# A change to a kernel

A Trainium2 kernel in raw Bass. Each change is traced through the code before it is run; then its result is given, and at the end why.

## The inputs

The reference program's inputs, by name, type and shape:

~~~text
x: float32 [16, 256, 128]
ctx_768: float32 [16, 64, 96]
L0_xattn_Wq: float32 [128, 512]
L0_xattn_Wk: float32 [96, 512]
L0_xattn_Wv: float32 [96, 512]
L0_xattn_Wout: float32 [512, 128]
L0_xattn_bout: float32 [128]
L0_ffn_W_router: float32 [128, 8]
L0_ffn_W_gate: float32 [8, 128, 256]
L0_ffn_b_gate: float32 [8, 256]
L0_ffn_W_up: float32 [8, 128, 256]
L0_ffn_b_up: float32 [8, 256]
L0_ffn_W_out: float32 [8, 256, 128]
L0_ffn_b_out: float32 [8, 128]
~~~

## The kernel

This version passes the check below. Parts that the changes do not touch are left out, as marked.

~~~python
from contextlib import ExitStack
import concourse.bass as bass
from concourse import mybir
F32 = mybir.dt.float32
F32R = mybir.dt.float32r
U32 = mybir.dt.uint32
ALU = mybir.AluOpType
ACT = mybir.ActivationFunctionType
AX_X = mybir.AxisListType.X
P = 128
EPS = 1e-5
NORM_EPS = 1e-8
def xattn_moe_kernel(nc, x, ctx_in, Wq, Wk, Wv, Wout, bout, Wr, Wg, bg, Wu, bu, Wo, bo, out):
    NB, SEQ, D = x.shape
    _, J, CD = ctx_in.shape
    INNER = Wq.shape[1]
    DH = 64
    H = INNER // DH
    HP = H // 2
    E, _, M = Wg.shape
    MC = M // P
    TOK = 512
    KT = TOK // P
    BT = TOK // SEQ
    NT = NB * SEQ // TOK
    CH = E * MC
    HB = H // 2
    SCALE = DH ** -0.5
    LAG = 3
    WB_PARTS = ((0, 1), (1, 4), (4, 8))
    NHB = 4
    PAIR = 2 * BT * J
# ... lines 33 to 35 left out
    ctxT_dram = [nc.dram_tensor(f"ctxT_{n}_scratch", (CD, (NT + 1) * BT * J), F32, kind="Internal").ap() for n in ("hi", "lo")]
    w_dram = nc.dram_tensor("expert_weights_scratch", (E, TOK), F32, kind="Internal").ap()
    with ExitStack() as stack:
        def sb(name, shape, dt=F32):
            return stack.enter_context(nc.sbuf_tensor(name, shape, dt))
        def sem(name):
            return stack.enter_context(nc.semaphore(name))
# ... lines 43 to 112 left out
        wst = sb("wst", [P, KT, 4 * E])
        wT = sb("wT", [4 * E, TOK])
        wT_r = sb("wT_r", [4 * E, TOK], F32R)
        wb = sb("wb", [P, E, TOK])
        ffn_tmp = sb("ffn_tmp", [P, 6, TOK])
        h_hi = sb("h_hi", [P, NHB, TOK], F32R)
        h_lo = sb("h_lo", [P, NHB, TOK], F32R)
        yT_sb = sb("yT_sb", [P, TOK])
        y_out = sb("y_out", [P, KT, D])
        def gate_sb(c):
            return ffn_tmp[:, c % 2, :]
        def gw_sb(c):
            return ffn_tmp[:, 2 + c % 2, :]
        def h_sb(c):
            return ffn_tmp[:, 4 + c % 2, :]
        def bank(name):
            return stack.enter_context(nc.psum_tensor(name, [P, 512], F32))
# ... lines 130 to 133 left out
        S_ps = bank("S_ps")
        O_ps = bank("O_ps")
        names = (
            "x_loaded wq_loaded wk_loaded wv_loaded wout_loaded ctx_loaded small_loaded ffn_w_loaded bo_loaded ident_ready prep_T wqT_read wkT_read wvT_read "
# ... lines 138 to 142 left out
            "ot_ready ot_read ott_ready x1_ready ln2_stats ln2_pow ln2_rstd xn2_ready "
            "x2T_ready x2T_hi x2T_lo router_ready route_step w_steps logits_ready route_exp w_ready wT_ready wT_done "
            "w_saved wb_loaded0 wb_loaded1 wb_loaded2 "
            "gate_ready gate_done gw_done up_ready h_done h_hi_done h_lo_done down_done "
            "y_read yT_ready y_added y_stored"
        ).split()
        S = {n: sem(n) for n in names}
        def wait(eng, name, value):
            if not isinstance(value, int) or value > 0:
                eng.wait_ge(S[name], value)
        def live(t):
            return t is not None and (not isinstance(t, int) or 0 <= t < NT)
        def first(t):
            return isinstance(t, int) and t == 0
        def prologue(t):
            return isinstance(t, int) and t < 2
        def ahead(t):
            return t if isinstance(t, int) else t % NT
        def walk(eng, step):
            for half, c in PROLOGUE:
                if half == 0:
                    step(-2, c, 0)
                elif half == 1:
                    step(-1, c, 1, early_on=False)
                else:
                    step(-1, c, 1, main_on=False)
            for c in range(5):
                step(0, c, 0)
            with eng.Fori(0, NT // 2 - 1) as pair:
                T = pair * 2
                for c in range(5, CH):
                    step(T, c, 0)
                for c in range(CH):
                    step(T + 1, c, 1)
                for c in range(5):
                    step(T + 2, c, 0)
            for c in range(5, CH):
                step(NT - 2, c, 0)
            for c in range(CH):
                step(NT - 1, c, 1)
            for c in range(5):
                step(NT, c, 0)
        PROLOGUE = ((0, 8), (0, 9), (2, 3), (0, 10), (0, 11), (0, 12), (0, 13), (0, 14), (0, 15), (1, 0), (2, 4), (1, 1), (2, 7), (1, 2), (1, 3), (1, 4), (1, 5), (1, 6), (2, 8), (1, 7), (2, 9), (1, 8), (2, 10), (1, 9), (1, 10), (1, 11), (2, 11), (1, 12), (2, 12), (1, 13), (2, 13), (1, 14), (2, 14), (1, 15), (2, 15))
        def as_f32(ap):
            return ap.bitcast(F32)
        def folded(n):
            return (S_ps, O_ps, gate_ps[0], gate_ps[1])[n][0:CD, :].rearrange("p (q d) -> p q d", d=D)
        def a_bank(tile, q):
            return ((O_ps, S_ps, up_ps[0], up_ps[1]) if prologue(tile) else (O_ps, S_ps) * 2)[q]
        def xT_bank(tile):
            return up_ps[1] if prologue(tile) and not first(tile) else T_ps
        def s_bank(tile, k):
            return up_ps[0] if prologue(tile) and k % 2 else S_ps
        def b_bank(tile, q):
            return gate_ps[q] if prologue(tile) else O_ps
        def pT_bank(tile, k):
            return T_ps if k % 2 == 0 else y_ps if first(tile) else O_ps
        def ot_bank(tile, b):
            return up_ps[0] if first(tile) and b == 1 else O_ps
        block = stack.enter_context(nc.Block())
        @block.sync
        def _(sp):
            sp.dma_start(probs[:, 0, :, :].rearrange("p h j -> p (h j)"), Wq).then_inc(S["wq_loaded"], 16)
            sp.dma_start(probs[0:CD, 1, :, :].rearrange("p h j -> p (h j)"), Wk).then_inc(S["wk_loaded"], 16)
            sp.dma_start(x1[:, :, :, :].rearrange("p a k d -> p (a k d)")[:, 0:8 * CD].rearrange("p (s c) -> p s c", c=CD),
                         ctx_in.rearrange("b j c -> (b j) c").rearrange("(s p) c -> p s c", p=P)
                         ).then_inc(S["ctx_loaded"], 16)
            sp.dma_start(x_raw[:, 0, :, :], x_t[0]).then_inc(S["x_loaded"], 16)
            sp.dma_start(probs[0:CD, 2, :, :].rearrange("p h j -> p (h j)"), Wv).then_inc(S["wv_loaded"], 16)
            sp.dma_start(probs[:, 3, :, :].rearrange("p h j -> p (h j)").rearrange("p (s d) -> p s d", d=D),
                         Wout.rearrange("(s p) d -> p s d", p=P)).then_inc(S["wout_loaded"], 16)
# ... lines 214 to 234 left out
            def step(T, c, odd, main_on=True, early_on=True):
                y_of, main, early = T - 1, T + 1 if main_on else None, T + 2 if early_on else None
                def index(t):
                    return t if isinstance(t, int) else sp.snap(t)
                if c == 4 and live(y_of):
                    at = index(y_of)
                    sp.wait_ge(S["y_added"], y_of + 1)
                    sp.dma_start(out_t[at], y_out[:, :, :]).then_inc(S["y_stored"], 16)
                if c == 7 and live(main) and live(T + 3):
                    at = index(ahead(T + 3))
                    sp.wait_ge(S["x1_ready"], main * 2 + 2)
                    sp.dma_start(x_raw[:, 1 - odd, :, :], x_t[at]).then_inc(S["x_loaded"], 16)
                if c in (8, 10) and live(early):
                    q = (c - 8) // 2
                    sp.wait_ge(S["b_lo_done"], early * 2 + q + 1)
                    wait(sp, "ot_ready", early * 2)
                    for b in range(BT):
                        for par in range(2):
                            for src, dst in ((bs_hi, b_hi), (bs_lo, b_lo)):
                                sp.dma_start(
                                    as_f32(dst[par * J:(par + 1) * J, b, 2 * q:2 * q + 2, :]),
                                    as_f32(src[b * J:(b + 1) * J, 4 * q:4 * q + 4, :]).rearrange(
                                        "p (n r) d -> p n r d", r=2)[:, :, par, :]).then_inc(S["b_moved"], 16)
                if c == 11 and live(early) and live(T + 3) and odd:
                    at = index(ahead(T + 3) * (BT * J))
                    sp.wait_ge(S["b_ready"], early * 2 + 2)
                    cols = slice(at, at + PAIR) if isinstance(T, int) else bass.ds(at, PAIR)
                    sp.dma_start(as_f32(ctxc_hi[:, :]), ctxT_dram[0][:, cols]).then_inc(S["ctxc_loaded"], 16)
                    sp.dma_start(as_f32(ctxc_lo[:, :]), ctxT_dram[1][:, cols]).then_inc(S["ctxc_loaded"], 16)
                if c == 14 and live(main):
                    sp.wait_ge(S["wT_done"], main * 2 + 1)
                    sp.dma_start(w_dram, wT[3 * E:4 * E, :]).then_inc(S["w_saved"], 16)
                    sp.wait_ge(S["w_saved"], main * 16 + 16)
                    if isinstance(main, int) and main == 0:
                        sp.wait_ge(S["w_lo_ready"], 2)
                    for n, (e0, e1) in enumerate(WB_PARTS):
                        if e1 == E:
                            wait(sp, "gw_done", T * CH + CH)
                        sp.dma_start(wb[:, e0:e1, :], w_dram[e0:e1, :].partition_broadcast(P)
                                     ).then_inc(S[f"wb_loaded{n}"], 16)
# ... lines 275 to 279 left out
        def _(pe):
            def mm3(o, w_h, w_l, m_h, m_l, start=True, stop=True):
                nc.tensor.matmul(o, w_h, m_h, start=start, stop=False)
                nc.tensor.matmul(o, w_h, m_l, start=False, stop=False)
                return nc.tensor.matmul(o, w_l, m_h, start=False, stop=stop)
# ... lines 285 to 299 left out
            for par in range(2):
                r = par * DH
                for q in range(HP):
                    last = nc.tensor.matmul((S_ps, O_ps)[par][0:CD, q * D:(q + 1) * D],
                                            ot_sb[r:r + DH, q * CD:(q + 1) * CD], wqT[r:r + DH, q * P:(q + 1) * P],
                                            start=True, stop=True)
# ... lines 306 to 319 left out
            def a_piece(early, q, ps):
                for i in range(2):
                    h = 2 * q + i
                    last = mm3(ps[:, i * PAIR:(i + 1) * PAIR], m_hi[:, h, :], m_lo[:, h, :], ctxc_hi[:, :], ctxc_lo[:, :])
                last.then_inc(S["a_ready"], 1)
            def xn_T(early):
                pe.wait_ge(S["xn_ready"], early + 1)
                for k in range(KT):
                    last = nc.tensor.transpose(xT_bank(early)[:, k * P:(k + 1) * P], xn[:, k, :], ident[:, :])
                last.then_inc(S["xT_ready"], 1)
# ... lines 330 to 351 left out
            def b_piece(early, odd_tile, q):
                w = slice(odd_tile * P, odd_tile * P + P)
                mm3(b_bank(early, q)[:, :], ctxc_hi[:, w], ctxc_lo[:, w],
                    n_hi[:, 4 * q:4 * q + 4, :].rearrange("p h d -> p (h d)"),
                    n_lo[:, 4 * q:4 * q + 4, :].rearrange("p h d -> p (h d)")).then_inc(S["b_ready"], 1)
            def scores(early, odd_tile, k):
                b = odd_tile * BT + k // 2
                w = slice(k * P, k * P + P)
                mm3(s_bank(early, k)[:, :], xnT_hi[:, w], xnT_lo[:, w], a_hi[:, b, :, :].rearrange("p h j -> p (h j)"),
                    a_lo[:, b, :, :].rearrange("p h j -> p (h j)")).then_inc(S["s_ready"], 1)
            def probs_T(a, k):
                pe.wait_ge(S["norm_done"], a * KT + k + 1)
                for q in range(HP):
                    last = nc.tensor.transpose(pT_bank(a, k)[:, q * P:(q + 1) * P],
                                               probs[:, k, 2 * q:2 * q + 2, :].rearrange("p h j -> p (h j)"),
                                               ident[:, :])
                last.then_inc(S["pT_ready"], 1)
            def attn_out(a, b):
                w = slice(b * SEQ, (b + 1) * SEQ)
                for q in range(HP):
                    last = mm3(ot_bank(a, b)[:, w], b_hi[:, b, q, :], b_lo[:, b, q, :], pT_hi[:, q, w], pT_lo[:, q, w],
                               start=(q == 0), stop=(q == HP - 1))
                last.then_inc(S["ot_ready"], 1)
            def step(T, c, odd, main_on=True, early_on=True):
                y_of, main, early = T - 1, T + 1 if main_on else None, T + 2 if early_on else None
                if live(T):
                    n = T * CH + c
# ... lines 379 to 381 left out
                    if c == 0 and isinstance(T, int) and T == 0:
                        pe.wait_ge(S["w_lo_ready"], 3)
                        pe.wait_ge(S["w_hi_ready"], 3)
                    wait(pe, "gate_done", n - 1)
                    mm3(gate_ps[c % 2][:, :], wg_hi[:, c, :], wg_lo[:, c, :], rhs_h, rhs_l).then_inc(S["gate_ready"], 1)
                    wait(pe, "h_done", n - 1)
                    mm3(up_ps[c % 2][:, :], wu_hi[:, c, :], wu_lo[:, c, :], rhs_h, rhs_l).then_inc(S["up_ready"], 1)
                t, d = (T, c - LAG) if c >= LAG else (T - 1, c - LAG + CH)
                if live(t):
                    if d == 0:
                        wait(pe, "y_read", t)
                        pe.wait_ge(S["wT_done"], t * 2 + 2)
                        if isinstance(t, int) and t == 0:
                            pe.wait_ge(S["bo_ready"], 32)
                            pe.wait_ge(S["prep_ctx_lo"], 2)
                        nc.tensor.matmul(y_ps[:, :], bo_hhl[:, :], wT_r[0:3 * E, :], start=True, stop=False)
                    pe.wait_ge(S["h_lo_done"], t * CH + d + 1)
                    mm3(y_ps[:, :], wo_hi[:, d, :], wo_lo[:, d, :], h_hi[:, d % NHB, :], h_lo[:, d % NHB, :],
                        start=False, stop=(d == CH - 1)).then_inc(S["down_done"], 1)
                if live(early):
                    if c in (5, 6) and not odd:
                        if c == 5:
                            pe.wait_ge(S["ctxc_loaded"], early * 16)
                            pe.wait_ge(S["ot_read"], early * 2)
                            pe.wait_ge(S["s_sub"], early * KT)
                        else:
                            pe.wait_ge(S["a_lo_done"], early * 2 + 2)
                        for q in (2 * (c - 5), 2 * (c - 5) + 1):
                            a_piece(early, q, a_bank(early, q))
                    if c == 7:
                        if not prologue(early):
                            pe.wait_ge(S["x1_ready"], early * 2)
                        xn_T(early)
                    if 8 <= c < 8 + KT:
                        k = c - 8
                        if k == 0:
                            pe.wait_ge(S["xT_lo"], early + 1)
                            pe.wait_ge(S["a_lo_done"], early * 2 + 4 if not odd else early * 2 + 2)
                        elif not prologue(early):
                            pe.wait_ge(S["s_sub"], early * KT + k)
                        elif k > 1:
                            pe.wait_ge(S["s_sub"], early * KT + k - 1)
                        scores(early, odd, k)
                    if c in (8, 10):
                        q = (c - 8) // 2
                        if prologue(early):
                            pe.wait_ge(S["prep_fold_lo"], 4)
                            wait(pe, "b_lo_done", early * 2)
                        elif q == 0:
                            wait(pe, "ot_read", early * 2)
                        else:
                            pe.wait_ge(S["b_lo_done"], early * 2 + 1)
                        b_piece(early, odd, q)
                if live(main):
                    if c == 0:
                        wait(pe, "wT_done", main * 2)
                        probs_T(main, 1)
                        pe.wait_ge(S["pT_lo_done"], main * KT + 1)
                        probs_T(main, 2)
                    if c == 1:
                        pe.wait_ge(S["pT_lo_done"], main * KT + 2)
                        probs_T(main, 3)
                if live(main):
                    if c == 2:
                        pe.wait_ge(S["b_moved"], main * 256 + 256)
                        pe.wait_ge(S["pT_lo_done"], main * KT + (2 if first(main) else 4))
                        attn_out(main, 0)
                    if c == 4:
                        pe.wait_ge(S["pT_lo_done"], main * KT + 4)
                        if not first(main):
                            pe.wait_ge(S["ot_read"], main * 2 + 1)
                        attn_out(main, 1)
# ... lines 454 to 460 left out
                if live(main):
# ... lines 462 to 479 left out
                    if c == 11:
# ... lines 481 to 485 left out
                        for k in range(KT):
                            w = slice(k * P, k * P + P)
                            o = O_ps[:, 2 * E * k:2 * E * (k + 1)]
                            nc.tensor.matmul(o, xn2T_hi[:, 1 - odd, w], wr_hl[:, :, :].rearrange("p a e -> p (a e)"),
                                             start=True, stop=False)
# ... lines 491 to 493 left out
                    if c == 14:
                        pe.wait_ge(S["w_ready"], main + 1)
                        for k in range(KT):
                            last = nc.tensor.transpose(O_ps[0:4 * E, k * P:(k + 1) * P], wst[:, k, :], ident[:, :])
                        last.then_inc(S["wT_ready"], 1)
                if c == 15 and live(early):
                    if first(early):
                        pe.wait_ge(S["bgu_ready"], 1)
                        pe.wait_ge(S["prep_ctx_lo"], 2)
# ... lines 503 to 505 left out
        def _(act):
            copy = nc.scalar.copy
            act.wait_ge(S["prep_T"], 1)
            copy(y_out[:, :, :].rearrange("p k d -> p (k d)"), gate_ps[0][:, :]).then_inc(S["wqT_read"], 1)
            def fold_hi(n):
                act.wait_ge(S["prep_fold"], n + 1)
                dst = (m_hi, m_hi, n_hi, n_hi)[n][:, :, :].rearrange("p (q r) d -> p r q d", r=2)[:, n % 2, :, :]
                nc.scalar.mul(dst, folded(n), SCALE if n < 2 else 1.0).then_inc(S["prep_fold_hi"], 1)
            def xn_apply(early, odd):
                act.wait_ge(S["ln1_rstd"], early + 1)
                act.wait_ge(S["x_loaded"], early * 16 + 16)
                for k in range(KT):
                    last = nc.scalar.activation(xn[:, k, :], x_raw[:, odd, k, :], ACT.Identity,
                                                bias=nmr[:, k:k + 1], scale=rstd[:, k:k + 1])
                last.then_inc(S["xn_ready"], 1)
            def a_hi_part(early, q):
                act.wait_ge(S["a_ready"], early * 2 + q + 1)
                copy(a_hi[:, :, 2 * q:2 * q + 2, :].rearrange("p b h j -> p h b j"),
                     a_bank(early, q)[:, :].rearrange("p (h b j) -> p h b j", h=2, j=J)).then_inc(S["a_hi_done"], 1)
            def xT_hi_part(early):
                act.wait_ge(S["xT_ready"], early + 1)
                copy(xnT_hi[:, :], xT_bank(early)[:, :]).then_inc(S["xT_hi"], 1)
            fold_hi(0)
            fold_hi(1)
            act.wait_ge(S["prep_ctx_T"], 1)
            copy(ctxc_hi[:, :], up_ps[1][0:CD, 0:PAIR])
            copy(ctxT_hi[:, 0:512], up_ps[1][0:CD, :]).then_inc(S["prep_ctx_hi"], 1)
            xn_apply(0, 0)
            act.wait_ge(S["prep_T"], 3)
            copy(yT_sb[:, 0:HP * CD], up_ps[0][:, 0:HP * CD]).then_inc(S["wvT_read"], 1)
            for q in range(4):
                a_hi_part(0, q)
            xT_hi_part(0)
            act.wait_ge(S["prep_ctx_T"], 2)
            copy(ctxT_hi[:, 512:1024], y_ps[0:CD, :]).then_inc(S["prep_ctx_hi"], 1)
            fold_hi(2)
            fold_hi(3)
            act.wait_ge(S["bgu_T"], 1)
            copy(bgu[:, :, :].rearrange("p a c -> p (a c)"), T_ps[:, 0:2 * CH]).then_inc(S["bgu_ready"], 1)
            act.wait_ge(S["small_loaded"], 64)
            copy(wr_hl[:, 0, :], wr_raw[:, :]).then_inc(S["wr_hi_ready"], 1)
            act.wait_ge(S["bo_loaded"], 48)
            copy(bo_hi[:, :], bo_raw[:, :]).then_inc(S["bo_hi_ready"], 1)
            def hidden_hi(T, c):
                t, d = (T, c - 1) if c >= 1 else (T - 1, CH - 1)
                if live(t):
                    act.wait_ge(S["h_done"], t * CH + d + 1)
                    wait(act, "down_done", t * CH + d - NHB + 1)
                    copy(h_hi[:, d % NHB, :], h_sb(d)).then_inc(S["h_hi_done"], 1)
            def step(T, c, odd, main_on=True, early_on=True):
                y_of, main, early = T - 1, T + 1 if main_on else None, T + 2 if early_on else None
                if c == 3 and live(y_of):
                    act.wait_ge(S["down_done"], y_of * CH + CH)
                    copy(yT_sb[:, :], y_ps[:, :]).then_inc(S["y_read"], 1)
                if live(T):
                    n = T * CH + c
                    act.wait_ge(S["gate_ready"], n + 1)
                    wait(act, "gw_done", n - 1)
                    nc.scalar.activation(gate_sb(c), gate_ps[c % 2][:, :], ACT.Silu, bias=bgu[:, 0, c:c + 1]
                                         ).then_inc(S["gate_done"], 1)
                if c == 12:
                    for i in range(2):
                        if live(early):
                            act.wait_ge(S["s_sub"], early * KT + 2 * i + 2)
                            nc.scalar.activation(probs[:, 2 * i:2 * i + 2, :, :], probs[:, 2 * i:2 * i + 2, :, :],
                                                 ACT.Exp).then_inc(S["exp_done"], 1)
                        if live(main) and i == 0:
                            act.wait_ge(S["logits_ready"], main + 1)
                            nc.scalar.activation(lg_e[:, :, :], lg_d[:, :, :], ACT.Exp).then_inc(S["route_exp"], 1)
                        if i == 0:
                            hidden_hi(T, c)
                elif c != 1:
                    hidden_hi(T, c)
                if first(early) and c in (9, 10, 12):
                    if c == 9:
                        act.wait_ge(S["ffn_w_loaded"], 48)
                    w, src = ((wg_hi, wb[:, 0:4, :]), (wu_hi, wb[:, 4:8, :]), (wo_hi, ffn_tmp[:, 0:4, :]))[min(c - 9, 2)]
                    copy(w[:, :, :].rearrange("p c n -> p (c n)"), src.rearrange("p a n -> p (a n)")
                         ).then_inc(S["w_hi_ready"], 1)
                if live(early):
                    if c == 4:
                        xn_apply(early, odd)
                    if c in (5, 6) and not odd:
                        a_hi_part(early, 2 * (c - 5))
                        a_hi_part(early, 2 * (c - 5) + 1)
                    if c == 7:
                        xT_hi_part(early)
                if live(main) and c == 7:
                    act.wait_ge(S["ln2_rstd"], main + 1)
                    for k in range(KT):
                        last = nc.scalar.activation(xn2[:, k, :], x1[:, 1 - odd, k, :], ACT.Identity,
                                                    bias=nmr[:, KT + k:KT + k + 1], scale=rstd[:, KT + k:KT + k + 1])
                    last.then_inc(S["xn2_ready"], 1)
                if live(early):
                    if c in (8, 10):
                        q = (c - 8) // 2
                        act.wait_ge(S["b_ready"], early * 2 + q + 1)
                        wait(act, "b_moved", early * 256)
                        copy(bs_hi[:, 4 * q:4 * q + 4, :].rearrange("p h d -> p (h d)"), b_bank(early, q)[:, :]
                             ).then_inc(S["b_hi_done"], 1)
                for a, k, on in ((early, 0, c == 15), (main, 1, c == 0), (main, 2, c == 0), (main, 3, c == 1)):
                    if on and live(a):
                        act.wait_ge(S["pT_ready"], a * KT + k + 1)
                        if first(a) and k == 0:
                            act.wait_ge(S["ctxT_saved"], 32)
                        copy(pT_hi[:, :, k * P:(k + 1) * P], pT_bank(a, k)[:, :].rearrange("p (q n) -> p q n", q=HP)
                             ).then_inc(S["pT_hi_done"], 1)
                if c == 1:
                    hidden_hi(T, c)
                if live(main):
                    if c in (2, 4):
                        b = (c - 2) // 2
                        act.wait_ge(S["ot_ready"], main * 2 + b + 1)
                        nc.scalar.activation(ot_sb[:, b * SEQ:(b + 1) * SEQ], ot_bank(main, b)[:, b * SEQ:(b + 1) * SEQ], ACT.Identity,
                                             bias=bout_col[:, 0:1]).then_inc(S["ot_read"], 1)
                    if c == 8:
                        act.wait_ge(S["x2T_ready"], main + 1)
                        copy(xn2T_hi[:, 1 - odd, :], T_ps[:, :]).then_inc(S["x2T_hi"], 1)
                    if c == 14:
                        act.wait_ge(S["wT_ready"], main + 1)
                        wait(act, "w_saved", main * 16)
                        copy(wT[:, :], O_ps[0:4 * E, :]).then_inc(S["wT_done"], 1)
                        copy(wT_r[:, :], O_ps[0:4 * E, :]).then_inc(S["wT_done"], 1)
            walk(act, step)
        @block.gpsimd
        def _(pool):
            nc.gpsimd.memset(ident[:, :], 0.0).then_inc(S["ident_ready"], 1)
            pool.wait_ge(S["ident_ready"], 1)
            nc.gpsimd.affine_select(out=ident[:, :], in_=ident[:, :], compare_op=ALU.not_equal, fill=1.0, base=0,
                                    pattern=[[-1, P]], channel_multiplier=1).then_inc(S["ident_ready"], 1)
            nc.gpsimd.memset(m_half[:, :], -0.5).then_inc(S["half_ready"], 1)
            nc.gpsimd.iota(iota_e[:, :, :], [[0, KT], [1, E]], base=0, channel_multiplier=0,
                           allow_small_or_imprecise_dtypes=True).then_inc(S["iota_ready"], 1)
            pool.wait_ge(S["small_loaded"], 64)
            pool.wait_ge(S["half_ready"], 1)
            def w_lo(n):
                hi, lo, src = ((wg_hi, wg_lo, wb[:, 0:4, :]), (wu_hi, wu_lo, wb[:, 4:8, :]),
                               (wo_hi, wo_lo, ffn_tmp[:, 0:4, :]))[n]
                pool.wait_ge(S["w_hi_ready"], n + 1)
                nc.gpsimd.tensor_tensor(lo[:, :, :].rearrange("p c n -> p (c n)"), src.rearrange("p a n -> p (a n)"),
                                        as_f32(hi[:, :, :].rearrange("p c n -> p (c n)")), ALU.subtract
                                        ).then_inc(S["w_lo_ready"], 1)
            def ln1_rstd(early):
                pool.wait_ge(S["ln1_stats"], early * 4 + 4)
                nc.gpsimd.tensor_tensor(rstd[:, 0:KT], var_eps[:, 0:KT], m_half[:, 0:KT], ALU.pow
                                        ).then_inc(S["ln1_pow"], 1)
                pool.wait_ge(S["ln1_pow"], early + 1)
                nc.gpsimd.tensor_tensor(nmr[:, 0:KT], neg_mean[:, 0:KT], rstd[:, 0:KT], ALU.mult
                                        ).then_inc(S["ln1_rstd"], 1)
            ln1_rstd(0)
            def step(T, c, odd, main_on=True, early_on=True):
                main, early = T + 1 if main_on else None, T + 2 if early_on else None
                if live(early) and c == 4:
                    ln1_rstd(early)
                if live(main) and c == 0:
                    norm(main, 3)
                if live(T):
                    n = T * CH + c
                    for part, (e0, _) in enumerate(WB_PARTS):
                        if c == e0 * MC:
                            pool.wait_ge(S[f"wb_loaded{part}"], T * 16 + 16)
                    pool.wait_ge(S["gate_done"], n + 1)
                    wait(pool, "h_done", n - 1)
                    nc.gpsimd.tensor_tensor(gw_sb(c), gate_sb(c), wb[:, c // MC, :], ALU.mult).then_inc(S["gw_done"], 1)
                if live(early):
                    if first(early) and c == 9:
                        w_lo(0)
                    if c == 13:
                        norm(early, 0)
                    if c == 14:
                        norm(early, 1)
                    if c == 15:
                        norm(early, 2)
                if live(main):
                    if first(main) and c in (1, 2):
                        w_lo(c)
                    if c == 6:
                        w = slice(KT, 2 * KT)
                        pool.wait_ge(S["ln2_stats"], main * 4 + 4)
                        nc.gpsimd.tensor_tensor(rstd[:, w], var_eps[:, w], m_half[:, w], ALU.pow
                                                ).then_inc(S["ln2_pow"], 1)
                        pool.wait_ge(S["ln2_pow"], main + 1)
                        nc.gpsimd.tensor_tensor(nmr[:, w], neg_mean[:, w], rstd[:, w], ALU.mult
                                                ).then_inc(S["ln2_rstd"], 1)
            def norm(a, k):
                pool.wait_ge(S["inv_done"], a * 2 + k // 2 + 1)
                nc.gpsimd.tensor_tensor(probs[:, k, :, :], probs[:, k, :, :],
                                        r_inv[:, k, :].unsqueeze(2).to_broadcast([P, H, J]), ALU.mult
                                        ).then_inc(S["norm_done"], 1)
            walk(pool, step)
        @block.vector
        def _(dve):
            V = nc.vector
            def stats(src, col, ks, base, name):
# ... lines 700 to 712 left out
                V.tensor_tensor(var_eps[:, w], v_eps[:, w], m_sq[:, w], ALU.add).then_inc(S[name], 1)
            def split_lo(lo, full, hi):
                return V.tensor_tensor(lo, full, as_f32(hi), ALU.subtract)
            def a_lo_part(early, q):
                dve.wait_ge(S["a_hi_done"], early * 2 + q + 1)
                w = (slice(None), slice(None), slice(2 * q, 2 * q + 2), slice(None))
                split_lo(a_lo[w].rearrange("p b h j -> p h b j"),
                         a_bank(early, q)[:, :].rearrange("p (h b j) -> p h b j", h=2, j=J),
                         a_hi[w].rearrange("p b h j -> p h b j")).then_inc(S["a_lo_done"], 1)
            def xT_lo_part(early):
                dve.wait_ge(S["xT_hi"], early + 1)
                split_lo(xnT_lo[:, :], xT_bank(early)[:, :], xnT_hi[:, :]).then_inc(S["xT_lo"], 1)
            def ctx_lo(n):
                dve.wait_ge(S["prep_ctx_hi"], n + 1)
                w = slice(n * 512, (n + 1) * 512)
                V.tensor_tensor(ctxT_lo[:, w], (up_ps[1], y_ps)[n][0:CD, :], as_f32(ctxT_hi[:, w]), ALU.subtract
                                ).then_inc(S["prep_ctx_lo"], 1)
            def fold_lo(n):
                dve.wait_ge(S["prep_fold_hi"], n + 1)
                hi, lo = ((m_hi, m_lo), (m_hi, m_lo), (n_hi, n_lo), (n_hi, n_lo))[n]
                hi, lo = (w[:, :, :].rearrange("p (q r) d -> p r q d", r=2)[:, n % 2, :, :] for w in (hi, lo))
                V.scalar_tensor_tensor(lo, folded(n), SCALE if n < 2 else 1.0, as_f32(hi), ALU.mult, ALU.subtract
                                       ).then_inc(S["prep_fold_lo"], 1)
            def ln1_stats(early, odd):
                dve.wait_ge(S["x_loaded"], early * 16 + 16)
                wait(dve, "ln1_rstd", early)
                stats(lambda k: x_raw[:, odd, k, :], 0, range(KT), early * 4, "ln1_stats")
            dve.wait_ge(S["prep_T"], 2)
# ... lines 741 to 753 left out
            fold_lo(3)
            dve.wait_ge(S["wr_hi_ready"], 1)
            V.tensor_tensor(wr_hl[:, 1, :], wr_raw[:, :], as_f32(wr_hl[:, 0, :]), ALU.subtract).then_inc(S["wr_ready"], 1)
            dve.wait_ge(S["bo_hi_ready"], 1)
            V.tensor_tensor(bo_lo[:, :], bo_raw[:, :], as_f32(bo_hi[:, :]), ALU.subtract).then_inc(S["bo_lo_ready"], 1)
            dve.wait_ge(S["iota_ready"], 1)
            dve.wait_ge(S["bgu_ready"], 1)
            ROUTE = 8
            def step(T, c, odd, main_on=True, early_on=True):
                y_of, main, early = T - 1, T + 1 if main_on else None, T + 2 if early_on else None
                for a, k, on in ((main, 0, c == 0), (main, 1, c == 1), (main, 2, c == 1), (main, 3, c == 2)):
                    if on and live(a):
                        dve.wait_ge(S["pT_hi_done"], a * KT + k + 1)
                        split_lo(pT_lo[:, :, k * P:(k + 1) * P], pT_bank(a, k)[:, :].rearrange("p (q n) -> p q n", q=HP),
                                 pT_hi[:, :, k * P:(k + 1) * P]).then_inc(S["pT_lo_done"], 1)
                if c == 4 and live(y_of):
                    dve.wait_ge(S["yT_ready"], y_of + 1)
                    V.tensor_tensor(y_out[:, :, :].rearrange("p k d -> p (k d)"), T_ps[:, :],
                                    x1[:, 1 - odd, :, :].rearrange("p k d -> p (k d)"), ALU.add).then_inc(S["y_added"], 1)
                if live(main):
                    if c in (5, 6):
                        b = c - 5
                        dve.wait_ge(S["ott_ready"], main * 2 + b + 1)
                        dve.wait_ge(S["x_loaded"], main * 16 + 16)
                        V.tensor_tensor(x1[:, 1 - odd, 2 * b:2 * b + 2, :],
                                        T_ps[:, b * SEQ:(b + 1) * SEQ].rearrange("p (k d) -> p k d", d=D),
                                        x_raw[:, 1 - odd, 2 * b:2 * b + 2, :], ALU.add).then_inc(S["x1_ready"], 1)
                if live(early):
                    if c == 8 and not first(early):
                        xT_lo_part(early)
                    if c in (6, 7) and not odd:
                        a_lo_part(early, 2 * (c - 6))
                        a_lo_part(early, 2 * (c - 6) + 1)
                    if 9 <= c < 9 + KT:
                        k = c - 9
                        s3 = s_bank(early, k)[:, :].rearrange("p (h j) -> p h j", h=H)
                        dve.wait_ge(S["s_ready"], early * KT + k + 1)
                        V.tensor_reduce(s_max[:, k, :], s3, AX_X, ALU.max).then_inc(S["s_maxed"], 1)
                        dve.wait_ge(S["s_maxed"], early * KT + k + 1)
                        V.tensor_tensor(probs[:, k, :, :], s3, s_max[:, k, :].unsqueeze(2).to_broadcast([P, H, J]),
                                        ALU.subtract).then_inc(S["s_sub"], 1)
                if live(main) and c == 10:
                    dve.wait_ge(S["x2T_hi"], main + 1)
                    split_lo(xn2T_lo[:, 1 - odd, :], T_ps[:, :], xn2T_hi[:, 1 - odd, :]).then_inc(S["x2T_lo"], 1)
                if live(early) and c in (9, 11):
                    q = (c - 9) // 2
                    dve.wait_ge(S["b_hi_done"], early * 2 + q + 1)
                    w = slice(4 * q, 4 * q + 4)
                    split_lo(bs_lo[:, w, :].rearrange("p h d -> p (h d)"), b_bank(early, q)[:, :],
                             bs_hi[:, w, :].rearrange("p h d -> p (h d)")).then_inc(S["b_lo_done"], 1)
                if c == 12:
                    hidden(T, c)
                if live(main) and c == 12:
                    at = main * ROUTE
                    o = O_ps[:, 0:KT * 2 * E].rearrange("p (k a e) -> p k a e", k=KT, a=2)
                    dve.wait_ge(S["router_ready"], main + 1)
                    V.tensor_copy(lg_lo[:, :, :], o[:, :, 1, :]).then_inc(S["route_step"], 1)
                    dve.wait_ge(S["route_step"], at + 1)
                    V.tensor_tensor(lg[:, :, :], o[:, :, 0, :], lg_lo[:, :, :], ALU.add).then_inc(S["route_step"], 1)
                    dve.wait_ge(S["route_step"], at + 2)
                    V.tensor_copy(lg_lo[:, :, :], lg[:, :, :])
                    for k in range(KT):
                        last = V.max(top[:, k, :], lg[:, k, :])
                    last.then_inc(S["route_step"], 1)
                    dve.wait_ge(S["route_step"], at + 3)
                    V.tensor_tensor(lg_d[:, :, :], lg[:, :, :], top[:, :, 0:1].to_broadcast([P, KT, E]), ALU.subtract
                                    ).then_inc(S["logits_ready"], 1)
                if live(y_of) and c == 14:
                    dve.wait_ge(S["y_stored"], y_of * 16 + 16)
                if c != 12:
                    hidden(T, c)
                t, d = (T, c - 2) if c >= 2 else (T - 1, c - 2 + CH)
                if live(t):
                    dve.wait_ge(S["h_hi_done"], t * CH + d + 1)
                    split_lo(h_lo[:, d % NHB, :], h_sb(d), h_hi[:, d % NHB, :]).then_inc(S["h_lo_done"], 1)
                if live(early) and c == 3:
                    ln1_stats(early, odd)
                if live(main) and c == 6:
                    dve.wait_ge(S["x1_ready"], main * 2 + 2)
                    stats(lambda k: x1[:, 1 - odd, k, :], KT, range(KT), main * 4, "ln2_stats")
                if live(main) and c == 12:
                    at = main * ROUTE
                    for k in range(KT):
                        last = V.max_index(top_at[:, k, :], top[:, k, :], lg[:, k, :])
                    last.then_inc(S["route_step"], 1)
                    dve.wait_ge(S["route_step"], at + 4)
                    V.tensor_tensor(oh1[:, :, :], iota_e[:, :, :], top_at[:, :, 0:1].to_broadcast([P, KT, E]),
                                    ALU.is_equal)
                    V.tensor_tensor(oh2[:, :, :], iota_e[:, :, :], top_at[:, :, 1:2].to_broadcast([P, KT, E]),
                                    ALU.is_equal).then_inc(S["route_step"], 1)
                    dve.wait_ge(S["route_step"], at + 5)
                    V.tensor_tensor(sel[:, :, :], oh1[:, :, :], oh2[:, :, :], ALU.add).then_inc(S["route_step"], 1)
                if live(main) and c == 13:
                    at = main * ROUTE
                    dve.wait_ge(S["route_exp"], main + 1)
                    dve.wait_ge(S["route_step"], at + 6)
                    V.tensor_tensor(sel_e[:, :, :], sel[:, :, :], lg_e[:, :, :], ALU.mult)
                    V.tensor_reduce(den_a[:, :], lg_e[:, :, :], AX_X, ALU.add).then_inc(S["route_step"], 1)
                    dve.wait_ge(S["route_step"], at + 7)
                    V.tensor_reduce(den_b[:, :], sel_e[:, :, :], AX_X, ALU.add).then_inc(S["route_step"], 1)
                    dve.wait_ge(S["route_step"], at + 8)
                    V.scalar_tensor_tensor(den[:, :], den_a[:, :], NORM_EPS, den_b[:, :], ALU.mult, ALU.add
                                           ).then_inc(S["w_steps"], 1)
                    dve.wait_ge(S["w_steps"], main * 3 + 1)
                    V.reciprocal(den_inv[:, :], den[:, :]).then_inc(S["w_steps"], 1)
                    dve.wait_ge(S["w_steps"], main * 3 + 2)
                    V.tensor_tensor(wst[:, :, 3 * E:4 * E], sel_e[:, :, :],
                                    den_inv[:, :].unsqueeze(2).to_broadcast([P, KT, E]), ALU.mult)
                    V.tensor_tensor(wst[:, :, 0:E].bitcast(F32R), sel_e[:, :, :],
                                    den_inv[:, :].unsqueeze(2).to_broadcast([P, KT, E]), ALU.mult)
                    V.tensor_tensor(wst[:, :, 2 * E:3 * E].bitcast(F32R), sel_e[:, :, :],
                                    den_inv[:, :].unsqueeze(2).to_broadcast([P, KT, E]), ALU.mult
                                    ).then_inc(S["w_steps"], 1)
                    dve.wait_ge(S["w_steps"], main * 3 + 3)
                    V.tensor_tensor(wst[:, :, E:2 * E], wst[:, :, 3 * E:4 * E], wst[:, :, 0:E], ALU.subtract
                                    ).then_inc(S["w_ready"], 1)
                if live(early) and c in (13, 14):
                    sums(early, c - 13)
            def hidden(T, c):
                t, d = (T, c - 1) if c >= 1 else (T - 1, c - 1 + CH)
                if live(t):
                    dve.wait_ge(S["gw_done"], t * CH + d + 1)
                    dve.wait_ge(S["up_ready"], t * CH + d + 1)
                    wait(dve, "h_lo_done", t * CH + d - 1)
                    V.scalar_tensor_tensor(h_sb(d), up_ps[d % 2][:, :], bgu[:, 1, d:d + 1], gw_sb(d), ALU.add, ALU.mult
                                           ).then_inc(S["h_done"], 1)
            def sums(a, i):
                w = slice(2 * i, 2 * i + 2)
                dve.wait_ge(S["exp_done"], a * 2 + i + 1)
                V.tensor_reduce(r_sum[:, w, :], probs[:, w, :, :], AX_X, ALU.add).then_inc(S["sums_done"], 1)
                dve.wait_ge(S["sums_done"], a * 2 + i + 1)
                V.reciprocal(r_inv[:, w, :], r_sum[:, w, :]).then_inc(S["inv_done"], 1)
            walk(dve, step)
_INS = ['x', 'ctx_768', 'L0_xattn_Wq', 'L0_xattn_Wk', 'L0_xattn_Wv', 'L0_xattn_Wout', 'L0_xattn_bout',
        'L0_ffn_W_router', 'L0_ffn_W_gate', 'L0_ffn_b_gate', 'L0_ffn_W_up', 'L0_ffn_b_up', 'L0_ffn_W_out',
        'L0_ffn_b_out']
_OUTS = [((16, 256, 128), 'float32')]
def kernel(**inputs):
    import numpy as _np
    import concourse.bacc as _bacc
    from concourse import mybir as _mybir
    from concourse.bass_utils import run_bass_kernel_spmd as _run
    nc = _bacc.Bacc("TRN2", target_bir_lowering=False, num_devices=1)
    arrays, args = {}, []
    for name in _INS:
        a = _np.ascontiguousarray(inputs[name])
        arrays[f"in_{name}_dram"] = a
        args.append(nc.dram_tensor(f"in_{name}_dram", a.shape, _mybir.dt.from_np(a.dtype), kind="ExternalInput").ap())
    for i, (shape, dtype) in enumerate(_OUTS):
        dt = _mybir.dt.from_np(_np.dtype(dtype))
        args.append(nc.dram_tensor(f"out_{i}_dram", shape, dt, kind="ExternalOutput").ap())
    xattn_moe_kernel(nc, *args)
    r = _run(nc, [arrays], core_ids=[0])
    got = tuple(r.results[0][f"out_{i}_dram"] for i in range(len(_OUTS)))
    return got[0]
~~~

## The check

Each version is built for the chip and then run in the instruction-level simulator with its race detector on. The run must end, and the outputs must be finite and agree with the reference within bounds. A version can fail by a data race, a semaphore race, a deadlock, NaN or inf, wrong values, a read of memory that it has not written, or a refusal by the build. The simulator fills memory that was never written with NaN and refuses most reads of bytes that still belong to an earlier tile.

## Change 1, to the kernel above

~~~diff
--- before.py
+++ after.py
@@ -182,7 +182,10 @@
                 step(NT - 1, c, 1)
             for c in range(5):
                 step(NT, c, 0)
-        PROLOGUE = ((0, 8), (0, 9), (2, 3), (0, 10), (0, 11), (0, 12), (0, 13), (0, 14), (0, 15), (1, 0), (2, 4), (1, 1), (2, 7), (1, 2), (1, 3), (1, 4), (1, 5), (1, 6), (2, 8), (1, 7), (2, 9), (1, 8), (2, 10), (1, 9), (1, 10), (1, 11), (2, 11), (1, 12), (2, 12), (1, 13), (2, 13), (1, 14), (2, 14), (1, 15), (2, 15))
+        PROLOGUE = ((0, 7), (0, 8), (2, 3), (0, 9), (0, 10), (0, 11), (0, 12), (0, 13), (0, 14), (0, 15), (1, 0),
+                    (2, 4), (1, 1), (2, 6), (1, 2), (1, 3), (1, 4), (1, 5), (1, 6), (2, 7), (1,
+                    7), (2, 8), (1, 8), (2, 9), (1, 9), (1, 10), (1, 11), (2, 10), (2, 11), (1,
+                    12), (2, 12), (1, 13), (2, 13), (1, 14), (2, 14), (1, 15), (2, 15))
         def as_f32(ap):
             return ap.bitcast(F32)
         def folded(n):
@@ -408,12 +411,12 @@
                             pe.wait_ge(S["a_lo_done"], early * 2 + 2)
                         for q in (2 * (c - 5), 2 * (c - 5) + 1):
                             a_piece(early, q, a_bank(early, q))
-                    if c == 7:
+                    if c == 6:
                         if not prologue(early):
                             pe.wait_ge(S["x1_ready"], early * 2)
                         xn_T(early)
-                    if 8 <= c < 8 + KT:
-                        k = c - 8
+                    if 7 <= c < 7 + KT:
+                        k = c - 7
                         if k == 0:
                             pe.wait_ge(S["xT_lo"], early + 1)
                             pe.wait_ge(S["a_lo_done"], early * 2 + 4 if not odd else early * 2 + 2)
@@ -574,7 +577,14 @@
                             nc.scalar.activation(lg_e[:, :, :], lg_d[:, :, :], ACT.Exp).then_inc(S["route_exp"], 1)
                         if i == 0:
                             hidden_hi(T, c)
-                elif c != 1:
+                elif c not in (1, 14):
+                    hidden_hi(T, c)
+                if live(main) and c == 14:
+                    act.wait_ge(S["wT_ready"], main + 1)
+                    wait(act, "w_saved", main * 16)
+                    copy(wT[:, :], O_ps[0:4 * E, :]).then_inc(S["wT_done"], 1)
+                    copy(wT_r[:, :], O_ps[0:4 * E, :]).then_inc(S["wT_done"], 1)
+                if c == 14:
                     hidden_hi(T, c)
                 if first(early) and c in (9, 10, 12):
                     if c == 9:
@@ -588,7 +598,7 @@
                     if c in (5, 6) and not odd:
                         a_hi_part(early, 2 * (c - 5))
                         a_hi_part(early, 2 * (c - 5) + 1)
-                    if c == 7:
+                    if c == 6:
                         xT_hi_part(early)
                 if live(main) and c == 7:
                     act.wait_ge(S["ln2_rstd"], main + 1)
@@ -621,11 +631,6 @@
                     if c == 8:
                         act.wait_ge(S["x2T_ready"], main + 1)
                         copy(xn2T_hi[:, 1 - odd, :], T_ps[:, :]).then_inc(S["x2T_hi"], 1)
-                    if c == 14:
-                        act.wait_ge(S["wT_ready"], main + 1)
-                        wait(act, "w_saved", main * 16)
-                        copy(wT[:, :], O_ps[0:4 * E, :]).then_inc(S["wT_done"], 1)
-                        copy(wT_r[:, :], O_ps[0:4 * E, :]).then_inc(S["wT_done"], 1)
             walk(act, step)
         @block.gpsimd
         def _(pool):
@@ -779,13 +784,13 @@
                                         T_ps[:, b * SEQ:(b + 1) * SEQ].rearrange("p (k d) -> p k d", d=D),
                                         x_raw[:, 1 - odd, 2 * b:2 * b + 2, :], ALU.add).then_inc(S["x1_ready"], 1)
                 if live(early):
-                    if c == 8 and not first(early):
+                    if c == 7 and not first(early):
                         xT_lo_part(early)
                     if c in (6, 7) and not odd:
                         a_lo_part(early, 2 * (c - 6))
                         a_lo_part(early, 2 * (c - 6) + 1)
-                    if 9 <= c < 9 + KT:
-                        k = c - 9
+                    if 8 <= c < 8 + KT:
+                        k = c - 8
                         s3 = s_bank(early, k)[:, :].rearrange("p (h j) -> p h j", h=H)
                         dve.wait_ge(S["s_ready"], early * KT + k + 1)
                         V.tensor_reduce(s_max[:, k, :], s3, AX_X, ALU.max).then_inc(S["s_maxed"], 1)
@@ -803,6 +808,7 @@
                              bs_hi[:, w, :].rearrange("p h d -> p (h d)")).then_inc(S["b_lo_done"], 1)
                 if c == 12:
                     hidden(T, c)
+                    hidden_lo(T, c)
                 if live(main) and c == 12:
                     at = main * ROUTE
                     o = O_ps[:, 0:KT * 2 * E].rearrange("p (k a e) -> p k a e", k=KT, a=2)
@@ -822,10 +828,8 @@
                     dve.wait_ge(S["y_stored"], y_of * 16 + 16)
                 if c != 12:
                     hidden(T, c)
-                t, d = (T, c - 2) if c >= 2 else (T - 1, c - 2 + CH)
-                if live(t):
-                    dve.wait_ge(S["h_hi_done"], t * CH + d + 1)
-                    split_lo(h_lo[:, d % NHB, :], h_sb(d), h_hi[:, d % NHB, :]).then_inc(S["h_lo_done"], 1)
+                if c != 12:
+                    hidden_lo(T, c)
                 if live(early) and c == 3:
                     ln1_stats(early, odd)
                 if live(main) and c == 6:
@@ -877,6 +881,11 @@
                     wait(dve, "h_lo_done", t * CH + d - 1)
                     V.scalar_tensor_tensor(h_sb(d), up_ps[d % 2][:, :], bgu[:, 1, d:d + 1], gw_sb(d), ALU.add, ALU.mult
                                            ).then_inc(S["h_done"], 1)
+            def hidden_lo(T, c):
+                t, d = (T, c - 2) if c >= 2 else (T - 1, c - 2 + CH)
+                if live(t):
+                    dve.wait_ge(S["h_hi_done"], t * CH + d + 1)
+                    split_lo(h_lo[:, d % NHB, :], h_sb(d), h_hi[:, d % NHB, :]).then_inc(S["h_lo_done"], 1)
             def sums(a, i):
                 w = slice(2 * i, 2 * i + 2)
                 dve.wait_ge(S["exp_done"], a * 2 + i + 1)
~~~

### Trace

1. The hunks in order.
- PROLOGUE gains (0, 7), uses (2, 6) where (2, 7) started, and adds (2, 7).
- PE: `xn_T` moves from c 7 to c 6, and scores from c 8..11 to c 7..10. Touches T_ps or up_ps[1], S_ps, up_ps[0], a_hi, a_lo.
- ACT: at c 14 the wT copies move ahead of `hidden_hi`; `xT_hi_part` moves to c 6.
- DVE: `xT_lo_part` moves to c 7, and the score reductions to c 8..11.
- DVE: the h_lo split becomes `hidden_lo`, and at c 12 it runs ahead of the routing. No buffer, shape or semaphore is new.

2. PROLOGUE on `walk`. Half 0 calls `step(-2, c, 0)`: T = -2, main = -1 (not live), early = 0 (live), odd = 0. The old half 0 ran c = 8..15; the new one also runs c = 7. The question is what every engine does at (T = -2, c = 7).
- SP: `if c == 7 and live(main)` is off.
- PE: scores(0, 0, 0), as intended.
- ACT: `if c == 7` for early has become c 6, the xn2 branch needs main, and `hidden_hi` needs live T. Nothing runs.
- Pool: nothing at c 7.
- DVE: `if c == 7 and not first(early)` is off, since early is 0. The next lines, `if c in (6, 7) and not odd:` with `a_lo_part(early, 2 * (c - 6))` and `a_lo_part(early, 2 * (c - 6) + 1)`, are on. They run `a_lo_part(0, 2)` and `a_lo_part(0, 3)`.

3. Whether those two calls are the first or a second execution for tile pair 0. PE's first scores wait is `pe.wait_ge(S["a_lo_done"], early * 2 + 4 if not odd ...)`, which is 4 for early = 0. Before the change PE reached it at step (0, 8), DVE's walk also began at (0, 8), and no DVE step with c >= 8 calls `a_lo_part`. The passing code could pass that wait only if DVE's setup ahead of the walk gave four increments. That setup is partly left out, but it is not touched by the diff, and ACT's printed setup does `a_hi_part(0, q)` for all four q. So q = 2 and 3 are now split a second time.

4. What orders the second execution. Its only wait is `dve.wait_ge(S["a_hi_done"], early * 2 + q + 1)`, thresholds 3 and 4, long met. Each call reads `a_bank(0, q)`, up_ps[0] for q = 2 and up_ps[1] for q = 3, and writes `a_lo[:, :, 2q:2q+2, :]`. On DVE the calls stand after `fold_lo(3)`, the wr and bo splits and the waits on iota_ready and bgu_ready.

5. PE at the same point. scores(0, 0, 0) waits for xT_lo >= 1 and a_lo_done >= 4. Both are supplied by DVE's setup, so PE need not wait for the repeated calls. The third matmul and the others of `mm3` read `a_lo[:, 0, :, :]`, heads 4 to 7 included, which the repeated calls write. No semaphore lies between this read and this write. DVE's next tie to PE is `s_ready` at (0, 8), after the repeated calls. That is an unordered read and write of a_lo in SBUF.

6. PE then takes (0, 8): k = 1. `prologue(early)` is true, so the `elif not prologue(early)` branch is skipped, and `elif k > 1` is false. No s_sub wait is issued. `s_bank(0, 1)` is up_ps[0], so TensorE writes up_ps[0] while the repeated `a_lo_part(0, 2)` may be reading it. The b_piece at c 8 waits for prep_fold_lo >= 4, but it is issued after scores in the step, so it orders nothing here. The Trainium skill's PSUM page says two engines on one bank and quadrant must be kept apart by a semaphore, since the hardware does not arbitrate. This pair has none, and if PE wins, a_lo receives score data minus a_hi.

7. The count afterwards. After the setup a_lo_done should be 4; it becomes 6. At early = 2, c = 6, PE waits `early * 2 + 2` = 6 before pieces q = 2, 3 overwrite O_ps and S_ps. That value is already present, so DVE may still be reading pieces 0 and 1. At c = 7 the wait for 8 is met two splits too soon. The same offset of 2 persists through every later pair. This is a second site of the same fault, met later.

8. Half 2 of the prologue: `step(-1, c, 1, main_on=False)`, early = 1, odd = 1. At (2, 6) PE runs xn_T(1) into up_ps[1], ACT xT_hi_part; at (2, 7) DVE runs xT_lo_part, and `not odd` skips a_lo_part. PE k = 0 waits for xT_lo >= 2 and a_lo_done >= 4. The repeat does not arise in this half.

9. Steady xn_T at c 6. It waits for x1_ready >= early * 2, which is main * 2 + 2 and is raised by DVE at c 6 after ott_ready. The PE instructions for ott are in left-out lines; if the second came after xn_T in step c 6 a cycle would form, but no printed line places it. This stays undecided. The T_ps read of the x1 add is closed by that wait.

10. ACT's c 14 order. wT_ready needs PE's transposes after w_ready from DVE c 13. Before them PE needs at c 14 h_lo_done for d = 11, done by DVE at c 13 from `hidden_hi` at c 13. Nothing before wT_ready needs hidden_hi of c 14, d = 13, so no cycle arises.

11. `hidden_lo` at c 12 waits for h_hi_done of d = 10, which ACT does at c 11. Its inputs `h_sb(10)` and h_hi slot 2 stay unmodified, because `hidden` for d = 12 waits on h_lo_done. It is defined before `walk(dve, step)`, so the name resolves.

12. Exp at ACT c 12 waits for s_sub 2i + 2, produced now at DVE c 8..11, so it is earlier than before. That closes.

13. Ranking. The a_lo overlap of step 5 and the up_ps[0] conflict of step 6 occur in the prologue, before any loop, on every schedule as accesses that nothing orders. The too-early waits of step 7 come later, and the possible cycle of step 9 would arise later still and rests on unseen lines. The forecast is a data race, first seen between DVE's repeated `a_lo_part` and PE's first scores.

Verdict before the run: it fails with a data race (chance of passing: 4 in 100).

### Result

The version failed with a data race.

~~~text
PsumBankConflict: PSUM bank conflict (core 0): DVE READ(up_ps0) and the earlier PE WRITE(up_ps0) both use PSUM bank 2, partitions 0-31, and nothing orders them: the earlier instruction is PE instruction #71 and engine DVE is only synchronized with PE instructions through #65.
Prior Instruction I-365 :  PE Matmult out=[dt.float32@up_ps0_set:[[512, 128], [1, 512]]] in=[dt.float32r@a_hi_set:[[2048, 128], [1, 512]], dt.float32r@xnT_lo_set+128:[[512, 128], [1, 128]]] start_tensor_calc=False stop_tensor_calc=True tile_size=(128, 128) tile_position=(0, 0)  update:S[s_ready]++1
Current Instruction I-2993 : DVE TensorTensor wait:S[a_hi_done]>=3 out=[dt.float32r@a_lo_set+256:[[2048, 128], [64, 2], [512, 4], [1, 64]]] in=[dt.float32@up_ps0_set:[[512, 128], [1, 512]], dt.float32@a_hi_set+256:[[2048, 128], [64, 2], [512, 4], [1, 64]]] op=AluOpType.subtract  update:S[a_lo_done]++1
~~~

## Trying a fix

Step 6 found it: I-2993, with `S[a_hi_done]>=3`, is the repeated `a_lo_part(0, 2)` reading up_ps0, and I-365, reading `xnT_lo_set+128`, is scores k = 1 writing it. Tile 0 needs the `first(early)` guard there, which also removes the surplus counts of step 7.

~~~diff
--- before.py
+++ after.py
@@ -787,5 +787,5 @@
                     if c == 7 and not first(early):
                         xT_lo_part(early)
-                    if c in (6, 7) and not odd:
+                    if c in (6, 7) and not odd and not first(early):
                         a_lo_part(early, 2 * (c - 6))
                         a_lo_part(early, 2 * (c - 6) + 1)
~~~

At (0, 7) DVE now runs no split, so a_lo_done stands at 4 when PE starts tile 0's scores, and every later threshold fits its pair again. Tiles from 2 on keep their splits, since `first` is false for them. The remaining risk is step 9: `xn_T` at c 6 waits for x1_ready, and a left-out transpose placed behind it would deadlock. DVE's x1 add at c 6 likely has its transpose by then. Chance of passing: 84 in 100.

The patched version passed the check.

The pass confirms that skipping the repeated splits for tile 0 is enough, with the scores still one step earlier; the patched version was not run on a chip. The patch cures the fault and adds no wait. It gives up only work done twice, and every hunk of the change stays. The forecast's "likely has its transpose by then" guessed at left-out lines; the run ended, so no deadlock arose. No printed line shows another place to mend.

## Why change 1 failed

The rule that decides the case, from the Trainium skill's PSUM page and the message, is that two engines on one bank and quadrant need ordering. Before the change half 0 began at `(0, 8)`, so no walk step for tile 0 reached the lines under `if c in (6, 7) and not odd:`.

A run on a chip could go wrong too. The page says colliding reads return wrong data; even without overlap a late read would put scores minus a_hi into a_lo (not run).

The trace in hindsight. Steps 2 and 6, which decide the case, hold.

Step 5 is false in "The third matmul and the others of `mm3` read": in scores a_lo is `m_l`, which only the second matmul of `mm3` reads; the third reads xnT_lo and a_hi. Its a_lo overlap survives through that second matmul, though the message does not name it.

Step 10 is false in "from `hidden_hi` at c 13": `hidden_hi` takes d = c - 1, so d = 11 is done at c 12. Its no-cycle finding survives.

Step 13 is false in "PE's first scores": the reported write is k = 1, the second, on up_ps[0].

Step 3 infers four setup splits from left-out DVE lines; both runs fit that. Step 7's surplus of 2 was never reached by a run, and the guard removes it. Step 9 rested on left-out lines; the patched version keeps `xn_T` at c 6 and ran to the end, so the feared cycle is not there. The patched version also keeps the changes of steps 10 and 11.

To carry over. When a software-pipeline stage is shifted and its prologue list gains a step index, run that index through every engine's step function and look for blocks that the setup had already executed for that tile.
